# A change to a kernel

A Trainium2 kernel in raw Bass. Each change is traced through the code before it is run; then its result is given, and at the end why.

## The inputs

From the reference program:

~~~python
kernel_name = 'mk_gnn_ffn_d2_gnn_r16_6e0166'
~~~

The reference program's inputs, by name, type and shape:

~~~text
x: float32 [6250, 256]
src: int32 [100000]
dst: int32 [100000]
edge_attr_64: float32 [100000, 64]
edge_weight: float32 [100000]
L0_gnn_w_self: float32 [256, 256]
L0_gnn_w_neigh: float32 [256, 256]
L0_ffn_sW1: float32 [256, 256]
L0_ffn_sb1: float32 [256]
L0_ffn_sW2: float32 [256, 128]
L0_ffn_sb2: float32 [128]
L0_ffn_sW3: float32 [128, 256]
L0_ffn_sb3: float32 [256]
L0_ffn_eW1: float32 [4, 256, 128]
L0_ffn_eb1: float32 [4, 128]
L0_ffn_eW2: float32 [4, 128, 64]
L0_ffn_eb2: float32 [4, 64]
L0_ffn_eW3: float32 [4, 64, 256]
L0_ffn_eb3: float32 [4, 256]
L0_ffn_gW: float32 [256, 4]
L0_ffn_gb: float32 [4]
L1_gnn_u: float32 [64, 128]
L1_gnn_W1: float32 [448, 512]
L1_gnn_b1: float32 [512]
L1_gnn_W2: float32 [512, 256]
L1_gnn_b2: float32 [256]
L1_ffn_Wg: float32 [8, 256]
L1_ffn_bg: float32 [8]
L1_ffn_W1: float32 [8, 1024, 256]
L1_ffn_b1: float32 [8, 1024]
L1_ffn_W2: float32 [8, 256, 1024]
L1_ffn_b2: float32 [8, 256]
~~~

## The kernel

This version passes the check below. Parts that the changes do not touch are left out, as marked.

~~~python
import concourse.bass as bass
from concourse import mybir
from contextlib import ExitStack
import itertools
import math
P = 128
D = 256
N = 6250
NT = -(-N // P)
NP = NT * P
G = 7
NG = NT // G
E = 100000
RUN = 4
NC = -(-E // (P * RUN)) * RUN
# ... lines 16 to 18 left out
RUNS = NC // RUN
# ... lines 20 to 29 left out
STEP4 = 16
HALF4 = 4
NI4 = -(-(-(-E // (P * RUN)) + NT - 1) // STEP4) * STEP4
# ... lines 33 to 42 left out
ITEMS4 = tuple((c1 - c0) // RUN + NT - 1 for c0, c1 in SEGMENTS)
NL = sum(ITEMS4)
ITS4 = NL // STEP4
ITS4_FIRST = ITEMS4[0] // STEP4
assert ITS4 * STEP4 + HALF4 == NL and max(ITEMS4) <= IJ * P
# ... lines 48 to 51 left out
EA = 64
ER = EA + 2
RING = 8
# ... lines 55 to 74 left out
ds = bass.ds
class Chain:
    def __init__(self, engine, sem, base=0):
        self.engine, self.sem, self.base, self.n = engine, sem, base, 0
    def add(self, instruction):
        self.n += 1
        instruction.then_inc(self.sem, 1)
    def sync(self):
        self.engine.wait_ge(self.sem, self.base + self.n)
def wide(v, n):
    return v[:, :].unsqueeze(2).to_broadcast([P, G, n])
# ... lines 86 to 102 left out
def build(nc, a, out):
# ... lines 104 to 110 left out
    with ctx:
# ... lines 112 to 117 left out
        psum = ctx.enter_context(nc.psum_tensor("psum", [P, 8, 512], f32))
        ident = sb("ident", [P, P])
        iota_r = sb("iota_r", [P, P])
# ... lines 121 to 127 left out
        acc = sb("acc", [P, NB, D], f32)
# ... lines 129 to 183 left out
        def top_two(own, gt, g1, rev, n):
            for v, o, eq, sc, key, src in (("v1", "o1", "eq", "sc", "k1", "g"), ("v2", "o2", "eq2", "sc2", "k2", "g2")):
# ... lines 186 to 192 left out
                own.add(nc.vector.tensor_tensor(gt[sc][:, :, :], gt[eq][:, :, :], rev[:, 0:n].unsqueeze(1).to_broadcast([P, G, n]), ALU.mult))
# ... lines 194 to 205 left out
        with ExitStack() as ph:
# ... lines 207 to 209 left out
            rows = sb("rows", [P, SLOTS * RUN, D], f32, ph)
            shared = sb("shared", [P, 5 * QJ * P], f32, ph)
            hot = shared[:, 0:RING * RUN * P].rearrange("p (u c n) -> p u c n", u=RING, c=RUN)
            raw_f = shared[0:QC, 0:3 * QJ * P].rearrange("p (n j e) -> p n j e", n=3, j=QJ)
            raw_i = shared[0:QC, 3 * QJ * P:5 * QJ * P].bitcast(i32).rearrange("p (n j e) -> p n j e", n=2, j=QJ)
            idx = sb("idx", [P, SLOTS * RUN], i32, ph)
# ... lines 216 to 257 left out
            kept = psum[:, RING - 2:RING, :].rearrange("p b n -> p (b n)")
            mask, iota_p = kept[:, 0:NC], kept[:, NC:NC + P]
            rank, pos = dst_f, sb("pos", [P, NC], f32, ph)
            def bank(u):
                return u if u < RING - 2 else u - AHEAD
            def evicted(u):
                return u + 1 + AHEAD if bank(u) in (RING - 2 - AHEAD, RING - 1 - AHEAD) else u + 1
# ... lines 265 to 272 left out
            with nc.Block() as block:
                @block.sync
                def _(sp):
# ... lines 276 to 293 left out
                    sp.dma_start(item_d.unsqueeze(0), row4_i[:, :, :]).then_inc(s_rst, 16)
                    sp.wait_ge(s_rst, 16)
                @block.gpsimd
                def _(pool):
                    own = Chain(pool, s_const)
# ... lines 299 to 322 left out
                    def gathers(it, first):
                        for u in range(SLOTS):
# ... lines 325 to 327 left out
                            if not first:
                                done = pool.value_load(row_i[0:1, 3, ds((it - 1) * SLOTS + u, 1)], min_val=1, max_val=NI4 + RING)
                                pool.wait_ge(s_mm, done)
                                alone(pool)
                            for c in range(u * RUN, (u + 1) * RUN):
# ... lines 333 to 351 left out
                def _(act):
                    act.wait_ge(s_own, 2)
                    act.wait_ge(s_const, 7)
                    act.dma_start(xd_d[NX * CAP:NX * CAP + SPARE * P, :].rearrange("(r p) d -> p r d", p=P),
                                  zero[:, :].unsqueeze(1).to_broadcast([P, SPARE, ED])).then_inc(s_xdz, 16)
# ... lines 357 to 374 left out
                    def indices(part, first):
                        c0, c1 = IDX_PARTS[part] * RUN, IDX_PARTS[part + 1] * RUN
# ... lines 377 to 394 left out
                    def weigh(it, u):
                        act.wait_ge(s_const, 1)
                        act.wait_ge(s_gat[u], it * (16 * RUN) + 16 * RUN)
                        for c in range(RUN):
                            row = rows[:, u * RUN + c, :]
                            last = nc.scalar.activation(row, row, ACT.Copy, scale=w_c[:, ds((it * SLOTS + u) * RUN + c, 1)])
                        last.then_inc(s_got, 1)
                    with act.Fori(0, COUNT_ITS) as it:
                        for u in range(SLOTS):
                            weigh(it, u)
                            if u + 1 in IDX_PARTS:
                                indices(IDX_PARTS.index(u + 1) - 1, (it + 1) * (SLOTS * RUN))
                            source_count(it * SLOTS + u + 1)
                    with act.Fori(COUNT_ITS, ITS - 1) as it:
                        for u in range(SLOTS):
                            weigh(it, u)
                            if u + 1 in IDX_PARTS:
                                indices(IDX_PARTS.index(u + 1) - 1, (it + 1) * (SLOTS * RUN))
# ... lines 413 to 416 left out
                def _(dve):
                    own = Chain(dve, s_own)
                    dve.sem_inc(s_acc, RING)
# ... lines 420 to 422 left out
                    own.add(nc.vector.tensor_copy(iota_r[:, :], iota_i[:, :]))
# ... lines 424 to 478 left out
                    def item_tables(runs_per_item, first, end):
# ... lines 480 to 494 left out
                        own.add(nc.vector.tensor_tensor(geq[:, :, :], iend[:, 0:NT].unsqueeze(1).to_broadcast([P, IJ, NT]),
                                                        item_f[:, :].unsqueeze(2).to_broadcast([P, IJ, NT]), ALU.is_le))
# ... lines 497 to 502 left out
                        own.add(nc.vector.tensor_tensor(prod[:, :, :], geq[:, :, :],
                                                        ddif[:, :].unsqueeze(1).to_broadcast([P, IJ, NT]), ALU.mult))
# ... lines 505 to 519 left out
                    item_tables(P * RUN, 0, RUNS)
                    own.add(nc.vector.tensor_scalar(sev_i[:, :], tab[:, 1, :], 9363.0, None, ALU.mult))
                    own.add(nc.vector.tensor_tensor(upto[:, :, :], item_f[:, :].unsqueeze(2).to_broadcast([P, IJ, NB]),
                                                    c0_i[:, 0:NB].unsqueeze(1).to_broadcast([P, IJ, NB]), ALU.subtract))
# ... lines 524 to 528 left out
                    own.add(nc.vector.tensor_tensor(upto[:, :, :], upto[:, :, :], ni[:, :].unsqueeze(1).to_broadcast([P, IJ, NB]), ALU.min))
# ... lines 530 to 532 left out
                    own.add(nc.vector.tensor_scalar(tab[:, 2, :], tab[:, 2, :], float(RUN), None, ALU.mult))
                    own.add(nc.vector.tensor_scalar(tab[:, 1, :], tab[:, 1, :], 1.0, None, ALU.add))
                    own.add(nc.vector.tensor_scalar(tab[:, 3, :], tab[:, 3, :], float(RING), None, ALU.add))
# ... lines 536 to 543 left out
                    own.add(nc.vector.tensor_copy(iota_p, iota_r[:, :]))
# ... lines 545 to 552 left out
                    def onehots(i, u, run):
                        dve.wait_ge(s_mm, i + 1)
                        nc.vector.scalar_tensor_tensor(
                            hot[:, u, :, :], iota_p.unsqueeze(1).to_broadcast([P, RUN, P]), tile_b0[:, ds(i, 1)],
                            dst_c[:, ds((run - 1) * RUN, RUN)].unsqueeze(2).to_broadcast([P, RUN, P]), ALU.add, ALU.is_equal).then_inc(s_hot, 1)
                    def products(first, half):
                        tiles = table(0, first + half * AHEAD)
                        runs = table(1, first + half * AHEAD + AHEAD)
                        for k in range(AHEAD):
                            u = half * AHEAD + k
                            onehots(first + u + AHEAD, (u + AHEAD) % RING, runs[k])
                            dve.wait_ge(s_mm, first + u + RING + 1)
                            dve.wait_ge(s_acc, first + u + RING)
                            there = acc[:, ds(tiles[k], 1), :].squeeze(1)
                            nc.vector.tensor_tensor(there, there, psum[:, bank(u), 0:D], ALU.add).then_inc(s_acc, 1)
# ... lines 568 to 570 left out
                    with dve.Fori(0, FIRST // RING) as it:
                        for half in range(2):
                            products(it * RING, half)
                    dve.wait_ge(s_acc, RING + FIRST)
# ... lines 575 to 583 left out
                    for n, (c0, c1) in enumerate(SEGMENTS):
# ... lines 585 to 589 left out
                        item_tables(P * RUN, c0 // RUN, c1 // RUN)
# ... lines 591 to 597 left out
                    with dve.Fori(FIRST // RING, UNTIL // RING) as it:
                        def ranks(r):
                            n = (it - FIRST // RING) * RANKS + r
# ... lines 601 to 610 left out
                        products(it * RING, 0)
                        ranks(0)
                        ranks(1)
                        products(it * RING, 1)
# ... lines 615 to 618 left out
                    with dve.Fori(UNTIL // RING, NI_A // RING) as it:
                        for half in range(2):
                            products(it * RING, half)
                @block.tensor
                def _(pe):
                    pe.sem_inc(s_mm, RING)
# ... lines 625 to 646 left out
                    for j in range(IJ):
                        nc.tensor.matmul(psum[:, 7, j * P:(j + 1) * P], tab[:, 0, j:j + 1].to_broadcast([P, P]), ident[:, :], start=True, stop=True)
# ... lines 649 to 651 left out
                    def products(it):
                        for half in range(2):
                            at = it * RING + half * AHEAD
                            slots = nc.values_load_multi_w_load_instructions(
                                row_i[0:1, 2, ds(at, AHEAD)], [mybir.EngineType.PE], min_val=0, max_val=(SLOTS - 1) * RUN,
                                skip_runtime_bounds_check_because="a slot is a run's number modulo SLOTS")[1]
                            for k in range(AHEAD):
                                u = half * AHEAD + k
                                pe.wait_ge(s_hot, it * RING + u + 1)
                                pe.wait_ge(s_acc, it * RING + evicted(u))
                                run = pe.value_load(row_i[0:1, 1, ds(at + k, 1)], min_val=1, max_val=RUNS)
                                pe.wait_ge(s_got, run)
                                for c in range(RUN):
                                    last = nc.tensor.matmul(psum[:, bank(u), 0:D], hot[:, u, c, :], rows[:, ds(slots[k] + c, 1), :].squeeze(1),
                                                            start=c == 0, stop=c == RUN - 1)
                                last.then_inc(s_mm, 1)
                    with pe.Fori(0, FIRST // RING) as it:
# ... lines 669 to 672 left out
                        last = nc.tensor.matmul(psum[:, 1, n * P:n * P + NB], upper[:, :], cnt[:, n, :], start=True, stop=True)
                    last.then_inc(s_off, 1)
                    for n in range(len(SEGMENTS)):
                        pe.wait_ge(s_tab, 2 + n)
                        in_rows(2 + n, (0, 1)).then_inc(s_tabT, 1)
                    pe.wait_ge(s_row, 2)
                    with pe.Fori(FIRST // RING, NI_A // RING) as it:
                        products(it)
        s_v5 = sem("l1_variance")
        s_sd5 = sem("l1_deviation")
        s_ln5 = sem("l1_rstd")
        s_a5 = sem("l1_rows")
        s_t5 = sem("l1_transposed")
        s_tc5 = sem("l1_columns")
        s_h5 = sem("l1_hidden_products")
        s_hc5 = sem("l1_hidden")
        s_hx = sem("l1_part_moved")
        flat = acc[:, :, :].rearrange("p b d -> p (b d)")
        sums = flat[:, 0:NB * P].rearrange("p (b n) -> p b n", b=NB)
        spare = flat[:, NB * P:NB * D]
        with ExitStack() as ph3:
            w_self = sb("w_self", [P, 2, D], f32, ph3)
            w_neigh = sb("w_neigh", [P, 2, D], f32, ph3)
            w1 = sb("w1", [P, 2, 6, P], f32, ph3)
            b1 = sb("b1", [P, 6], f32, ph3)
            w2s = sb("w2s", [P, 2, P], f32, ph3)
            w2e = sb("w2e", [P, 4, P // 2], f32, ph3)
            b2 = sb("b2", [P, 3], f32, ph3)
            w3 = sb("w3", [P, 3, D], f32, ph3)
            b3 = sb("b3", [5, D], f32, ph3)
            gw = sb("gw", [P, 2, 4], f32, ph3)
            gb = sb("gb", [1, 4], f32, ph3)
            pair = sb("pair", [4, 2, P], f32, ph3)
            rev = sb("rev", [P, 8], f32, ph3)
            rev_i = sb("rev_i", [P, 8], i32, ph3)
            xs = sb("xs", [P, G, 2 * D], f32, ph3)
            tT = sb("tT", [P, 4, 4, P], f32, ph3)
            ss = sb("ss", [P, G], f32, ph3)
            nrm = sb("nrm", [P, G], f32, ph3)
            rn = sb("rn", [P, G], f32, ph3)
            ln = {n: sb("ln_" + n, s, f32, ph3) for n, s in
                  (("stats", [P, G, 6]), ("mv", [P, G, 2]), ("sd", [P, G]), ("rstd", [P, G]), ("nmr", [P, G]), ("nil", [P, 4]))}
            yT = sb("yT", [P, 2, G * P], f32, ph3)
            h1 = sb("h1", [P, 6, G * P], f32, ph3)
            h2 = sb("h2", [P, 3, G * P], f32, ph3)
            gt = {n: sb("gt_" + n, [P, G, 4], f32, ph3) for n in ("l", "e", "g", "eq", "sc", "o1", "g2", "eq2", "sc2", "o2")}
            g1 = {n: sb("g1_" + n, [P, G], f32, ph3) for n in ("m", "s", "r", "v1", "k1", "v2", "k2", "d", "x", "t", "w1", "w2")}
            cf = sb("cf", [P, G, 5], f32, ph3)
            cfT = sb("cfT", [5, G * P], f32, ph3)
            gw1 = sb("gw1", [P, 2, 4, P], f32, ph3)
            aggT = sums[0:EA + 1, :, :]
            rows4 = spare[:, 0:STEP4 * RUN * ER].rearrange("p (u c f) -> p u c f", u=STEP4, c=RUN)
            tables = spare[:, STEP4 * RUN * ER:STEP4 * RUN * ER + 3 * NL].rearrange("p (n i) -> p n i", n=3)
# ... lines 726 to 731 stand in the diff
            s_prd = sem("l1_products")
            s_add = sem("l1_added")
            s_row4 = [sem(f"l1_rows_loaded{u}") for u in range(STEP4)]
            s_deg = sem("l1_degrees_in_psum")
            s_deg_in = sem("l1_degrees_moved")
            s_w3 = sem("weights")
            s_own3 = sem("l0_vector_own")
            s_c3 = sem("l0_constants")
            s_a = sem("l0_normalised")
            s_t1 = sem("l0_transposed")
            s_t1c = sem("l0_columns")
            s_gnn = sem("l0_gnn_products")
            s_ss = sem("l0_squares")
            s_nrm = sem("l0_norms")
            s_v3 = sem("l0_variance")
            s_sd3 = sem("l0_deviation")
            s_ln3 = sem("l0_rstd")
            s_y = sem("l0_ffn_rows")
            s_t2 = sem("l0_ffn_transposed")
            s_yT = sem("l0_ffn_columns")
            s_h1 = sem("l0_hidden1_products")
            s_h1c = sem("l0_hidden1")
            s_h2 = sem("l0_hidden2_products")
            s_h2c = sem("l0_hidden2")
            s_lg = sem("l0_logits")
            s_mx = sem("l0_shifted")
            s_ex = sem("l0_exponentials")
            s_df = sem("l0_gate_gap")
            s_ex2 = sem("l0_gate_ratio")
            s_cf = sem("l0_coefficients")
            s_cT = sem("l0_coefficients_transposed")
            s_cTc = sem("l0_coefficient_columns")
            s_gbr = sem("l0_gates_spread")
            s_h2g = sem("l0_hidden2_gated")
            s_y3 = sem("l0_ffn_products")
            s_x2 = sem("l0_rows_done")
            with nc.Block() as block:
                @block.sync
                def _(sp):
                    attr = a["attr"].rearrange("(p c) f -> p c f", p=P)
                    for dst, src in (
                        (gw1[:, :, :, :], a["g_W1"][0:D, :].rearrange("(c p) (m n) -> p c m n", p=P, n=P)),
                        (w_self[:, :, :], a["w_self"].rearrange("(c p) n -> p c n", p=P)),
                        (w_neigh[:, :, :], a["w_neigh"].rearrange("(c p) n -> p c n", p=P)),
                        (w1[:, :, 0:2, :], a["sW1"].rearrange("(c p) (m n) -> p c m n", p=P, n=P)),
                        (w2s[:, :, :], a["sW2"].rearrange("(c p) n -> p c n", p=P)),
                        (w2e[:, :, :], a["eW2"].rearrange("e p n -> p e n")),
                        (w3[:, 0, :], a["sW3"]),
                        (w3[:, 1:3, :], a["eW3"].rearrange("(q e) k n -> (e k) q n", q=2)),
                        (b3[0:4, :], a["eb3"]),
                        (b3[4:5, :], a["sb3"].unsqueeze(0)),
                        (gw[:, :, :], a["gW"].rearrange("(c p) n -> p c n", p=P)),
                        (gb[:, :], a["gb"].unsqueeze(0)),
                        (b1[:, 0:2], a["sb1"].rearrange("(m p) -> p m", p=P)),
                        (b1[:, 2:6], a["eb1"].rearrange("e p -> p e")),
                        (b2[:, 0:1], a["sb2"].unsqueeze(1)),
# ... lines 788 to 798 left out
                    sp.wait_ge(s_add, RING + NL)
                    sp.dma_start(degrees_d.unsqueeze(0), aggT[EA:EA + 1, :, :]).then_inc(s_deg_in, 16)
# ... lines 801 to 804 left out
                def _(pool):
                    own = Chain(pool, s_c3)
# ... lines 807 to 868 left out
                def _(act):
# ... lines 870 to 932 left out
                    def runs_of(first, count):
                        return nc.values_load_multi_w_load_instructions(
                            items4[1:2, ds(first, count)], [mybir.EngineType.Activation], min_val=0, max_val=NC // RUN - 1,
                            skip_runtime_bounds_check_because="a run's number is clamped to its segment's last")[1]
                    def load(it, u, run):
                        act.wait_ge(s_prd, it * STEP4 + u + 1)
                        act.dma_start(rows4[:, u, :, :], edges_d[ds(run * (P * RUN), P * RUN), :].rearrange(
                            "(p c) f -> p c f", c=RUN)).then_inc(s_row4[u], 16)
                    def loads(it):
                        for half in range(2):
                            runs = runs_of(it * STEP4 + half * RING, RING)
                            for k in range(RING):
                                load(it, half * RING + k, runs[k])
# ... lines 946 to 951 left out
                    runs = runs_of(ITS4 * STEP4, HALF4)
                    for u in range(HALF4):
                        load(ITS4, u, runs[u])
                @block.tensor
                def _(pe):
# ... lines 957 to 960 left out
                    with pe.Fori(0, NG) as g:
# ... lines 962 to 1008 left out
                                                     start=c == 0, stop=False)
                                last = nc.tensor.matmul(psum[:, 0, k * 4:k * 4 + 4], ones[0:1, :], gb[:, :], start=False, stop=True)
                            return last
                        hidden1(0)
                        logits(range(0, 4))
                        hidden1(1)
                        logits(range(4, G)).then_inc(s_lg, 1)
                        for m in range(2, 6):
                            hidden1(m)
                        pe.wait_ge(s_h1c, g * 6 + 5)
                        halves_of(4, 0, lambda c: w2s[:, c, :], lambda c: h1[:, c, :]).then_inc(s_h2, 1)
                        for q in range(2):
                            if q:
                                pe.wait_ge(s_h2c, g * 3 + 1)
                            else:
                                pe.wait_ge(s_h1c, g * 6 + 6)
                            for n, (c0, c1) in enumerate(HALVES):
                                for c in range(2):
                                    last = nc.tensor.matmul(psum[c * (P // 2):(c + 1) * (P // 2), 6 - 2 * q + n, 0:c1 - c0],
                                                            w2e[:, 2 * q + c, :], h1[:, 2 + 2 * q + c, c0:c1], start=True, stop=True)
                            last.then_inc(s_h2, 1)
                        pe.wait_ge(s_cf, g + 1)
                        for n, (c0, c1) in enumerate(HALVES):
                            for k in range(c0 // P, c1 // P):
                                last = nc.tensor.transpose(psum[0:5, n, k * P - c0:(k + 1) * P - c0], cf[:, k, :], ident[:, :])
                        last.then_inc(s_cT, 1)
                        pe.wait_ge(s_cTc, g + 1)
                        for q in range(2):
                            for n, (c0, c1) in enumerate(HALVES):
                                last = nc.tensor.matmul(psum[:, 2 * q + n, 0:c1 - c0], pair[:, q, :], cfT[0:4, c0:c1], start=True, stop=True)
                            last.then_inc(s_gbr, 1)
                        pe.wait_ge(s_h2c, g * 3 + 3)
                        pe.wait_ge(s_h2g, g * 2 + 2)
                        for ks in FOURS:
                            for k in ks:
                                there = psum[:, 4 + k // 2, k % 2 * D:(k % 2 + 1) * D]
                                for m in range(3):
                                    nc.tensor.matmul(there, h2[:, m, k * P:(k + 1) * P], w3[:, m, :], start=m == 0, stop=False)
                                last = nc.tensor.matmul(there, cfT[:, k * P:(k + 1) * P], b3[:, :], start=False, stop=True)
                            last.then_inc(s_y3, 1)
                        for r, ks in enumerate(FOURS):
                            pe.wait_ge(s_a5, g * 2 + r + 1)
                            for k in ks:
                                for c in range(2):
                                    at = k % 2 * D + c * P
                                    last = nc.tensor.transpose(psum[:, k // 2, at:at + P], xs[:, k, c * P:(c + 1) * P], ident[:, :])
                            last.then_inc(s_t5, 1)
                        pe.wait_ge(s_tc5, g * 2 + 2)
                        for m in range(4):
                            if m >= 2:
                                pe.wait_ge(s_hc5, g * 4 + m)
                            halves_of(4 + 2 * (m % 2), m, lambda c: gw1[:, c, m, :], lambda c: yT[:, c, :]).then_inc(s_h5, 1)
                    pe.wait_ge(s_hc5, NG * 4 + 1)
# ... lines 1062 to 1070 stand in the diff
                        for u in range(STEP4):
                            products(it, u)
                    for u in range(HALF4):
                        products(ITS4, u)
                    pe.wait_ge(s_deg_in, 32)
                    nc.tensor.transpose(psum[:, HALF4, 0:NB], degrees[:, :], ident[0:NB, 0:NB]).then_inc(s_deg, 1)
                @block.vector
                def _(dve):
                    dve.wait_ge(s_c3, 7)
                    nc.vector.tensor_copy(rev[:, :], rev_i[:, :]).then_inc(s_own3, 1)
                    with dve.Fori(0, NG) as g:
                        own = Chain(dve, s_own3, 1 + g * DENSE0_OWN)
                        def turned(bank, ks):
                            here = banks(bank + ks[0] // 2, len(ks) * D).rearrange("p (k c n) -> p c k n", c=2, n=P)
                            there = yT[:, :, ks[0] * P:(ks[-1] + 1) * P].rearrange("p c (k n) -> p c k n", n=P)
                            return nc.vector.tensor_copy(there, here)
                        for j, ks in enumerate(PAIRS):
                            dve.wait_ge(s_t1, g * 4 + j + 1)
                            if j >= 2:
                                dve.wait_ge(s_gnn, g * 4 + j - 1)
                            u = ks[0] % 4
                            nc.vector.tensor_copy(tT[:, u:u + len(ks), :, :].rearrange("p k c n -> p (k c n)"),
                                                  banks(4 + u, len(ks) * 4 * P)).then_inc(s_t1c, 1)
                        dve.wait_ge(s_nrm, g + 1)
                        own.add(nc.vector.tensor_scalar(nrm[:, :], nrm[:, :], 1e-12, None, ALU.max))
                        own.sync()
                        own.add(nc.vector.reciprocal(rn[:, :], nrm[:, :]))
                        own.sync()
                        for k in range(G):
                            x = xr[:, ds(g * G + k, 1), :].squeeze(1)
                            last = nc.vector.scalar_tensor_tensor(x, psum[:, k // 2, k % 2 * D:(k % 2 + 1) * D], rn[:, k:k + 1], x,
                                                                  ALU.mult, ALU.add)
                        own.add(last)
                        own.sync()
                        normalise(dve, own, xr, g, ln, s_v3, s_sd3, s_ln3)
                        for r, ks in enumerate(FOURS):
                            dve.wait_ge(s_t2, g * 2 + r + 2)
                            turned(4, ks).then_inc(s_yT, 1)
                        dve.wait_ge(s_lg, g + 1)
                        logits = psum[:, 0, 0:4 * G].rearrange("p (k e) -> p k e", e=4)
                        own.add(nc.vector.tensor_reduce(g1["m"][:, :], logits, AX.X, ALU.max))
                        own.sync()
                        nc.vector.tensor_tensor(gt["l"][:, :, :], logits, wide(g1["m"], 4), ALU.subtract).then_inc(s_mx, 1)
                        dve.wait_ge(s_ex, g + 1)
                        own.add(nc.vector.tensor_reduce(g1["s"][:, :], gt["e"][:, :, :], AX.X, ALU.add))
                        own.sync()
                        own.add(nc.vector.reciprocal(g1["r"][:, :], g1["s"][:, :]))
                        own.sync()
                        own.add(nc.vector.tensor_tensor(gt["g"][:, :, :], gt["e"][:, :, :], wide(g1["r"], 4), ALU.mult))
                        own.sync()
                        top_two(own, gt, g1, rev, 4)
                        nc.vector.tensor_tensor(g1["d"][:, :], g1["v2"][:, :], g1["v1"][:, :], ALU.subtract).then_inc(s_df, 1)
                        dve.wait_ge(s_ex2, g + 1)
                        two_weights(own, g1)
                        nc.vector.tensor_tensor(gt["g2"][:, :, :], gt["o1"][:, :, :], wide(g1["w1"], 4), ALU.mult)
                        own.add(nc.vector.tensor_tensor(gt["e"][:, :, :], gt["o2"][:, :, :], wide(g1["w2"], 4), ALU.mult))
                        own.sync()
                        nc.vector.tensor_tensor(cf[:, :, 0:4], gt["g2"][:, :, :], gt["e"][:, :, :], ALU.add).then_inc(s_cf, 1)
                        dve.wait_ge(s_cT, g + 1)
                        nc.vector.tensor_copy(cfT[:, :], banks(0, G * P)[0:5, :]).then_inc(s_cTc, 1)
                        for q in range(2):
                            dve.wait_ge(s_gbr, g * 2 + q + 1)
                            dve.wait_ge(s_h2c, g * 3 + q + 2)
                            nc.vector.tensor_tensor(h2[:, 1 + q, :], h2[:, 1 + q, :], banks(2 * q, G * P), ALU.mult).then_inc(s_h2g, 1)
                        for r, ks in enumerate(FOURS):
                            dve.wait_ge(s_y3, g * 2 + r + 1)
                            x = xr[:, ds(g * G + ks[0], len(ks)), :].rearrange("p k d -> p (k d)")
                            nc.vector.tensor_tensor(x, banks(4 + 2 * r, len(ks) * D), x, ALU.add).then_inc(s_x2, 1)
                        dve.wait_ge(s_x2, g * 2 + 2 + 1)
                        normalise(dve, own, xr, g, ln, s_v5, s_sd5, s_ln5)
                        for r, ks in enumerate(FOURS):
                            dve.wait_ge(s_t5, g * 2 + r + 1)
                            turned(0, ks).then_inc(s_tc5, 1)
                        assert own.n == DENSE0_OWN, own.n
                    dve.sem_inc(s_add, RING)
                    own = Chain(dve, s_own4)
                    dve.wait_ge(s_a, NG * len(PAIRS))
                    dve.wait_ge(s_hx, NG * 16 + 1)
# ... lines 1149 to 1160 stand in the diff
                    def add(it, u, tile):
# ... lines 1162 to 1168 stand in the diff
                            skip_runtime_bounds_check_because="a tile's number is a count of at most NB - 1 buckets")[1]
                    with dve.Fori(0, ITS4) as it:
                        for quarter in range(4):
                            tiles = tiles_of(it * STEP4 + quarter * HALF4)
                            for k in range(HALF4):
                                u = quarter * HALF4 + k
                                if quarter < 3:
                                    onehots(it, u + HALF4)
                                else:
                                    onehots(it + 1, k)
                                add(it, u, tiles[k])
                    tiles = tiles_of(ITS4 * STEP4)
                    for u in range(HALF4):
                        add(ITS4, u, tiles[u])
                    dve.wait_ge(s_deg, 1)
                    nc.vector.tensor_scalar(rcount[:, :], psum[:, HALF4, 0:NB], 1.0, None, ALU.max).then_inc(s_own4, 1)
                    dve.wait_ge(s_own4, own.n + 1)
                    nc.vector.reciprocal(rcount[:, :], rcount[:, :]).then_inc(s_own4, 1)
        early.close()
        run0 = sb("run0", [P, NX])
        run6 = sb("run6", [P, NX])
        weights = ctx.enter_context(ExitStack())
        fw2 = sb("fw2", [P, NX, HX // P, D], f32, weights)
        fb1 = sb("fb1", [P, NX, HX // P], f32, weights)
        s_w7 = sem("moe_weights")
        s_n7 = sem("moe_counts")
        s_o7 = sem("moe_offsets")
        s_pl7 = sem("moe_places")
        s_free = sem("moe_dispatch_done")
        s_pad = sem("moe_filled")
        s_sum = sem("rows_stored_out")
        s_dp = [sem(f"moe_slot_moved{k}") for k in range(G)]
        with ExitStack() as ph6:
            gw1e = spare[0:EA, 3 * G * ED + D:3 * G * ED + D + 4 * P].rearrange("p (m n) -> p m n", m=4)
            u0 = sb("u0", [P, 1], f32, ph6)
            gb1 = sb("gb1", [P, 4], f32, ph6)
            hbias = sb("hbias", [P, 4], f32, ph6)
            gw2 = sb("gw2", [P, 4, D], f32, ph6)
            gb2 = spare[:, 3 * G * ED:3 * G * ED + D]
            fg = sb("fg", [P, 2, NX], f32, ph6)
            fbg = spare[:, 3 * G * ED + D + 4 * P + 0 * NX:3 * G * ED + D + 4 * P + 1 * NX]
            rev5 = spare[:, 3 * G * ED + D + 4 * P + 1 * NX:3 * G * ED + D + 4 * P + 2 * NX]
            rev5_i = spare[:, 3 * G * ED + D + 4 * P + 2 * NX:3 * G * ED + D + 4 * P + 3 * NX].bitcast(i32)
            spread = sb("spread", [P, G, P], f32, ph6)
            xs6 = spare[:, 0:3 * G * ED].rearrange("p (u k d) -> p u k d", u=3, k=G)
            token = sb("token", [P, NT], i32, ph6)
            hx5 = sb("hx5", [P, 4, G * P], f32, ph6)
            h5 = sb("h5", [P, 4, G * P], f32, ph6)
            gw1u = h5[:, :, 0:P]
            yT5 = sb("yT5", [P, 2, 2, P], f32, ph6)
            ln6 = {n: sb("ln6_" + n, s, f32, ph6) for n, s in
                   (("stats", [P, G, 6]), ("mv", [P, G, 2]), ("sd", [P, G]), ("rstd", [P, G]), ("nmr", [P, G]), ("nil", [P, 4]))}
            gt5 = {n: sb("gt5_" + n, [P, G, NX], f32, ph6) for n in ("g", "eq", "sc", "o1", "g2", "eq2", "sc2", "o2")}
# ... lines 1222 to 1301 left out
            with nc.Block() as block:
                @block.sync
                def _(sp):
                    with nc.allow_non_contiguous_dma(reason="a few hundred biases"):
                        for dst, src in (
                            (gw1e[:, :, :], a["g_W1"][D:D + EA, :].rearrange("p (m n) -> p m n", n=P)),
                            (gw1u, a["g_W1"][D + EA:D + EA + P, :].rearrange("p (m n) -> p m n", n=P)),
                            (u0[:, :], a["g_u"][0, :].unsqueeze(1)),
# ... lines 1310 to 1376 left out
                def _(pool):
# ... lines 1378 to 1383 left out
                    def bias(g):
                        x = xr[:, ds(g * G, G), :]
                        pool.tensor_tensor(x, x, gb2[:, :].unsqueeze(1).to_broadcast([P, G, D]), ALU.add).then_inc(s_c5, 1)
# ... lines 1387 to 1542 left out
                def _(pe):
# ... lines 1544 to 1547 left out
                    def reciprocals(g):
                        pe.wait_ge(s_a5, A5_BASE + g + 1)
                        for n, (c0, c1) in enumerate(HALVES):
                            nc.tensor.matmul(psum[0:EA, n, 0:c1 - c0], ones[:, 0:EA], spread[:, c0 // P:c1 // P, :].rearrange("p k n -> p (k n)"),
                                             start=True, stop=True).then_inc(s_t5, 1)
                    def hidden(g):
                        pe.wait_ge(s_tc5, T5_BASE + g * 2 + 2)
                        pe.wait_ge(s_x3, g * G)
                        for q in range(8):
# ... lines 1557 to 1559 left out
                            mean = aggT[0:EA, ds(g * G + c0 // P, (c1 - c0) // P), :].rearrange("p k n -> p (k n)")
# ... lines 1561 to 1691 left out
                def _(dve):
                    own = Chain(dve, s_own5)
# ... lines 1694 to 1699 left out
                    def node_columns(g):
                        for n, (c0, c1) in enumerate(HALVES):
                            dve.wait_ge(s_t5, T5_BASE + g * 2 + n + 1)
                            mean = aggT[0:EA, ds(g * G + c0 // P, (c1 - c0) // P), :]
                            nc.vector.tensor_tensor(mean, mean, psum[0:EA, n, 0:c1 - c0].rearrange("p (k n) -> p k n", n=P), ALU.mult).then_inc(s_tc5, 1)
# ... lines 1705 to 1733 left out
                        nc.vector.scalar_tensor_tensor(ln6["nmr"][:, :], ln6["mv"][:, :, 0], -1.0, ln6["rstd"][:, :],
                                                       ALU.mult, ALU.mult).then_inc(s_ln6, 1)
                    def gates(g):
                        dve.wait_ge(s_lg6, g + 1)
                        nc.vector.tensor_tensor(gt5["g"][:, :, :], psum[:, 2, 0:NX * G].rearrange("p (k e) -> p k e", e=NX),
                                                fbg[:, :].unsqueeze(1).to_broadcast([P, G, NX]), ALU.add).then_inc(s_gl6, 1)
                        dve.wait_ge(s_gl6, g + 2)
                        top_two(own, gt5, g5, rev5, NX)
                        nc.vector.tensor_tensor(g5["d"][:, :], g5["v2"][:, :], g5["v1"][:, :], ALU.subtract).then_inc(s_df6, 1)
                        dve.wait_ge(s_ex6, g + 1)
                        two_weights(own, g5)
                        own.add(nc.vector.tensor_copy(xs6[:, g % 3, :, D].bitcast(i32), token[:, ds(g * G, G)]))
                        own.add(nc.vector.tensor_tensor(gt5["sc"][:, :, :], gt5["o1"][:, :, :], wide(g5["w1"], NX), ALU.mult))
                        own.add(nc.vector.tensor_tensor(gt5["sc2"][:, :, :], gt5["o2"][:, :, :], wide(g5["w2"], NX), ALU.mult))
                        own.add(nc.vector.tensor_tensor(both6[:, :, :], gt5["o1"][:, :, :], gt5["o2"][:, :, :], ALU.add))
                        own.sync()
                        nc.vector.tensor_reduce(cnt6[:, :], both6[:, :, :].rearrange("p t e -> p e t"), AX.X, ALU.add).then_inc(s_n7, 1)
                        own.add(nc.vector.tensor_tensor(xs6[:, g % 3, :, D + 1:ED], gt5["sc"][:, :, :], gt5["sc2"][:, :, :], ALU.add))
                    def places(g):
                        dve.wait_ge(s_o7, g + 1)
                        own.add(nc.vector.tensor_tensor(bas6[:, :], psum[:, 3, NX:2 * NX], run6[:, :], ALU.add))
                        own.sync()
                        own.add(nc.vector.tensor_tensor(run6[:, :], psum[:, 3, 0:NX], run6[:, :], ALU.add))
                        for e in range(NX):
                            own.add(nc.vector.tensor_tensor_scan(pos6[:, :, e], both6[:, :, e], both6[:, :, e], bas6[:, e:e + 1], ALU.add, ALU.bypass))
                        own.sync()
                        for n, of in enumerate(("o1", "o2")):
                            own.add(nc.vector.tensor_tensor(sel6[:, n, :, :], gt5[of][:, :, :], pos6[:, :, :], ALU.mult))
                        own.sync()
                        for n in range(2):
                            own.add(nc.vector.tensor_reduce(pl6[:, n, :], sel6[:, n, :, :], AX.X, ALU.add))
                        own.sync()
                        nc.vector.tensor_copy(id6[:, g % 3, :, :], pl6[:, :, :]).then_inc(s_pl7, 1)
                        own.sync()
                    own.sync()
                    node_columns(0)
                    add_parts(0)
                    node_columns(1)
                    node_sums(0, range(G))
                    for g in range(1, NG):
                        deviations(g - 1)
                        add_parts(g)
                        if g + 1 < NG:
                            node_columns(g + 1)
                        if g >= 2:
                            gates(g - 2)
                        node_sums(g, range(4))
                        if g >= 2:
                            places(g - 2)
                        node_sums(g, range(4, G))
                    deviations(NG - 1)
                    gates(NG - 2)
                    places(NG - 2)
                    gates(NG - 1)
                    places(NG - 1)
                    own = Chain(dve, s_own4, 4)
                    nc.vector.memset(zero8[:, 0:D], 0.0).then_inc(s_n7, 1)
                    nc.vector.memset(zero8[:, D + 1:ED], 0.0).then_inc(s_n7, 1)
                    own.add(nc.vector.tensor_scalar(part_f[:, :], part_i[:, :], 1.0, None, ALU.add))
                    own.add(nc.vector.tensor_tensor(nb_f[:, :], run6[:, :], run0[:, :], ALU.subtract))
                    own.sync()
                    own.add(nc.vector.tensor_tensor(pad_f[:, :], part_f[:, :], run6[:, :], ALU.add))
                    own.add(nc.vector.tensor_copy(nb_i[:, :], nb_f[:, :]))
                    own.sync()
                    nc.vector.tensor_copy(pad_i[:, :], pad_f[:, :]).then_inc(s_pl7, 1)
                    own.add(nc.vector.tensor_scalar(nb_s[:, :], nb_i[:, :], 8, None, ALU.arith_shift_right))
                    own.add(nc.vector.tensor_copy(off_f[:, :], off_i[:, :]))
                    own.add(nc.vector.memset(end8[:, :, 0:1], 0.0))
                    own.add(nc.vector.memset(used8[:, NX:NX + 1], 0.0))
                    own.sync()
                    own.add(nc.vector.tensor_copy(more8[:, :], nb_s[:, :]))
                    own.sync()
                    own.add(nc.vector.tensor_tensor_scan(jump8[:, 0, :], more8[:, :], more8[:, :], 0.0, ALU.add, ALU.bypass))
                    own.sync()
                    own.add(nc.vector.tensor_scalar(end8[:, 0, 1:NX + 1], jump8[:, 0, :], float(NWIDE), float(W), ALU.min, ALU.mult))
                    own.sync()
                    own.add(nc.vector.tensor_tensor(used8[:, 0:NX], end8[:, 0, 1:NX + 1], end8[:, 0, 0:NX], ALU.subtract))
                    own.sync()
                    own.add(nc.vector.tensor_tensor(nb_f[:, :], nb_f[:, :], used8[:, 0:NX], ALU.subtract))
                    own.add(nc.vector.tensor_scalar(jump8[:, 0, :], used8[:, 0:NX], -1.0, float(CAP), ALU.mult, ALU.add))
                    own.add(nc.vector.tensor_tensor(jump8[:, 1, :], used8[:, 1:NX + 1], used8[:, 0:NX], ALU.subtract))
                    own.sync()
                    own.add(nc.vector.tensor_scalar(nb_i[:, :], nb_f[:, :], float(P - 1), None, ALU.add))
                    own.sync()
                    own.add(nc.vector.tensor_scalar(nb_s[:, :], nb_i[:, :], 7, None, ALU.arith_shift_right))
                    own.sync()
                    own.add(nc.vector.tensor_scalar(more8[:, :], nb_s[:, :], float(P), None, ALU.mult))
                    own.sync()
                    own.add(nc.vector.tensor_tensor_scan(end8[:, 1, 1:NX + 1], more8[:, :], more8[:, :], 0.0, ALU.add, ALU.bypass))
                    own.add(nc.vector.scalar_tensor_tensor(jump8[:, 1, :], jump8[:, 1, :], float(CAP), more8[:, :], ALU.add, ALU.subtract))
                    own.sync()
                    def kinds():
                        return ((0, 0, NWIDE + 2), (1, NWIDE + 2, NTAB))
                    for k, a0, a1 in kinds():
                        own.add(nc.vector.tensor_tensor(ge8[:, a0:a1, :], end8[0:1, k, 1:NX + 1].unsqueeze(1).to_broadcast([1, a1 - a0, NX]),
                                                        off_f[:, a0:a1].unsqueeze(2).to_broadcast([1, a1 - a0, NX]), ALU.is_le))
                    own.sync()
                    own.add(nc.vector.tensor_reduce(row_b[:, :], ge8[:, :, 0:NX - 1], AX.X, ALU.add))
                    own.sync()
                    own.add(nc.vector.tensor_copy(etab[:, :], row_b[:, :]))
                    for k, a0, a1 in kinds():
                        own.add(nc.vector.tensor_tensor(ge8[:, a0:a1, :], ge8[:, a0:a1, :],
                                                        jump8[0:1, k, :].unsqueeze(1).to_broadcast([1, a1 - a0, NX]), ALU.mult))
                    own.sync()
                    own.add(nc.vector.tensor_reduce(row_b[:, :], ge8[:, :, :], AX.X, ALU.add))
                    own.add(nc.vector.tensor_scalar(off_f[:, NWIDE + 2:NTAB], off_f[:, NWIDE + 2:NTAB], used8[0:1, 0:1], None, ALU.add))
                    own.sync()
                    own.add(nc.vector.tensor_tensor(row_b[:, :], off_f[:, :], row_b[:, :], ALU.add))
                    own.sync()
                    own.add(nc.vector.tensor_copy(rtab[:, :], row_b[:, :]))
                    own.sync()
                    dve.sem_inc(s_tab, 1)
# ... lines 1846 to 1930 left out
~~~

## The check

Each version is built for the chip and then run in the instruction-level simulator with its race detector on. The run must end, and the outputs must be finite and agree with the reference within bounds. A version can fail by a data race, a semaphore race, a deadlock, NaN or inf, wrong values, a read of memory that it has not written, or a refusal by the build. The simulator fills memory that was never written with NaN and refuses most reads of bytes that still belong to an earlier tile.

## Change 1, to the kernel above

~~~diff
--- before.py
+++ after.py
@@ -726,6 +726,11 @@
             items4, tile_bi, tile_b = tables[0:2, 0, :].bitcast(i32), tables[:, 1, :].bitcast(i32), tables[:, 2, :]
             degrees = spare[0:NB, STEP4 * RUN * ER + 3 * NL:STEP4 * RUN * ER + 3 * NL + P]
             hot4 = h1[:, :, :].rearrange("p m n -> p (m n)")[:, 0:RING * RUN * P].rearrange("p (u c n) -> p u c n", u=RING, c=RUN)
+            iota4 = psum[:, RING - 1, 0:P]
+            def bank4(u):
+                return u % RING if u % RING < RING - 1 else u % RING - HALF4
+            def freed4(u):
+                return u + 1 + HALF4 if bank4(u) == RING - 1 - HALF4 else u + 1
             LANDED = tuple(tuple(sum(16 * EACH for b in range(c1 // EACH) if b % TURNS == turn) for turn in range(TURNS)) for c0, c1 in SEGMENTS)
             s_own4 = sem("later_vector_own")
             s_one = sem("l1_onehot_ready")
@@ -1062,9 +1067,9 @@
                     pe.sem_inc(s_prd, STEP4)
                     def products(it, u):
                         pe.wait_ge(s_one, it * STEP4 + u + 1)
-                        pe.wait_ge(s_add, it * STEP4 + u + 1)
+                        pe.wait_ge(s_add, it * STEP4 + freed4(u))
                         for c in range(RUN):
-                            last = nc.tensor.matmul(psum[0:EA + 1, u % RING, 0:P], rows4[:, u, c, 0:EA + 1], hot4[:, u % RING, c, :],
+                            last = nc.tensor.matmul(psum[0:EA + 1, bank4(u), 0:P], rows4[:, u, c, 0:EA + 1], hot4[:, u % RING, c, :],
                                                     start=c == 0, stop=c == RUN - 1)
                         last.then_inc(s_prd, 1)
                     with pe.Fori(0, ITS4) as it:
@@ -1149,12 +1154,13 @@
                     own.add(nc.vector.memset(aggT[:, :, :], 0.0))
                     dve.wait_ge(s_rst, 48)
                     own.add(nc.vector.tensor_scalar(tile_b[:, :], tile_bi[:, :], float(P), None, ALU.mult))
+                    own.add(nc.vector.tensor_copy(iota4, iota_r[:, :]))
                     own.sync()
                     def onehots(it, u):
                         dve.wait_ge(s_row4[u], it * 16 + 16)
                         dve.wait_ge(s_prd, STEP4 - RING + it * STEP4 + u + 1)
                         nc.vector.scalar_tensor_tensor(
-                            hot4[:, u % RING, :, :], iota_r[:, :].unsqueeze(1).to_broadcast([P, RUN, P]), tile_b[:, ds(it * STEP4 + u, 1)],
+                            hot4[:, u % RING, :, :], iota4.unsqueeze(1).to_broadcast([P, RUN, P]), tile_b[:, ds(it * STEP4 + u, 1)],
                             rows4[:, u, :, EA + 1:EA + 2].bitcast(i32).to_broadcast([P, RUN, P]), ALU.add, ALU.is_equal).then_inc(s_one, 1)
                     for u in range(HALF4):
                         onehots(0, u)
@@ -1162,7 +1168,7 @@
                         dve.wait_ge(s_prd, STEP4 + it * STEP4 + u + 1)
                         dve.wait_ge(s_add, RING + it * STEP4 + u)
                         there = aggT[:, ds(tile, 1), :].squeeze(1)
-                        nc.vector.tensor_tensor(there, there, psum[0:EA + 1, u % RING, 0:P], ALU.add).then_inc(s_add, 1)
+                        nc.vector.tensor_tensor(there, there, psum[0:EA + 1, bank4(u), 0:P], ALU.add).then_inc(s_add, 1)
                     def tiles_of(first):
                         return nc.values_load_multi_w_load_instructions(
                             items4[0:1, ds(first, HALF4)], [mybir.EngineType.DVE], min_val=0, max_val=NB - 1,
~~~

### Trace

1. Hunks in the diff's order.
 - Hunk 1 adds `iota4 = psum[:, RING - 1, 0:P]` (bank 7, columns 0 to 127), `bank4` and `freed4`.
 - Hunk 2 (PE) changes the `s_add` wait from `u + 1` to `freed4(u)`, and the output bank from `u % RING` to `bank4(u)`.
 - Hunk 3 (DVE) adds `own.add(nc.vector.tensor_copy(iota4, iota_r[:, :]))` on the chain over `s_own4`, and makes `onehots` read `iota4` in place of `iota_r`.
 - Hunk 4 (DVE) makes `add` read `bank4(u)`.

2. Bank map. `bank4(u)` gives 0 to 6 for u % 8 below 7, and 7 - 4 = 3 for u % 8 equal to 7. So u = 3, 7, 11, 15 all use bank 3, and no product reaches bank 7. Both PE and `add` call the same function, so writer and reader agree on every item.

3. Question: does a product overwrite bank 3 before the previous sum has been read? `s_add` starts at RING = 8, and stands at 8 + i + 1 after add i.
 - Item 3 waits for 8, which is met at the start, and bank 3 has no earlier user in this loop.
 - Item 7 waits for 7 + 1 + 4 = 12, which is add 3 done.
 - Item 11 waits for 16, which is add 7.
 - Item 19 (it = 1, u = 3) waits for 16 + 8 = 24, which is add 15.
 - Item 4 waits for 5, met at once; item 12 waits for 13, which is add 4, the last user of bank 4.
 - In the tail, u = 3 waits for ITS4*16 + 8, which is add ITS4*16 - 1.
 The line `pe.wait_ge(s_add, it * STEP4 + freed4(u))` covers each reuse.

4. Question: can the tighter wait close a cycle? DVE issues `onehots` for items 0 to 3, then alternates onehots(i+4) and add(i). onehots(i+4) waits for `s_prd` at i + 13, which is product i - 4. add(i) waits for product i. Product i needs onehots(i), issued four adds earlier, and at most add(i-4). Every dependency points to an earlier item. For product 7: onehots(7) is issued before add(3), add(3) waits for product 3, and product 3 waits only for 8. There is no hang.

5. Operand rules. The copy writes fp32 to PSUM from SBUF, which VectorE may do. The `scalar_tensor_tensor` now has one PSUM tensor (`iota4`), one SBUF tensor (`rows4`) and a pointer scalar. The Trainium skill's PSUM page limits a VectorE instruction to one tensor input from PSUM and excludes pointer scalars from that count, so this is legal. Columns 0 to 127 of bank 7 are fully written before they are read.

6. Bank 7 before the copy: `halves_of(4 + 2 * (m % 2), ...)` for m = 3 can use banks 6 and 7 in the last dense group. DVE waits for `s_hx` at NG*16 + 1 before the memset and the copy. That semaphore counts moved parts, and `hot4` over `h1` needs the same completion. The lines that evict the bank and raise `s_hx` are left out, so this order is not fully shown; nothing printed contradicts it. The final transpose writes bank 4 after `s_deg_in` reaches 32, which follows all the adds.

7. Neighbours of the added copy on DVE. `own.sync()` follows it and waits for base 0 + n. Before the change n was 2 (the `aggT` memset and the `tile_b` multiply); now n is 3. The wait for 3 therefore covers the copy before `onehots` reads `iota4`.

8. Question: who else counts `s_own4`? At the end of the block, the `rcount` max increments it, `dve.wait_ge(s_own4, own.n + 1)` follows `own.n` and now waits for 4, and the reciprocal increments it again. The total was 2 + 1 + 1 = 4. It is now 3 + 1 + 1 = 5.

9. The later block holds `own = Chain(dve, s_own4, 4)`. Its base is the literal 4, which matched the old total exactly. No hunk touches that line. From here the semaphore holds 5 when the chain assumes 4, and every `sync` asks for one completion fewer than were issued.

10. Trip through that chain. `part_f` is add 1 and `nb_f` is add 2, and `own.sync()` waits for 4 + 2 = 6. The semaphore starts at 5, so the completion of `part_f` alone makes 6. `nb_f` may still be in flight. Then `pad_f` reads `part_f`, which is done, and `tensor_copy(nb_i, nb_f)` reads `nb_f` with no wait that covers its write.

11. A sharper case follows. `own.add(nc.vector.tensor_copy(more8[:, :], nb_s[:, :]))` is followed by `own.sync()`, then by `tensor_tensor_scan(jump8[:, 0, :], more8[:, :], more8[:, :], ...)`. The target is met by the increment before the copy's own, so the scan may start while `more8` is being written. The same holds from `jump8` to `end8`, and from `end8` to `used8`. The Trainium skill's Vector page states that the drain does not make a same-engine read-after-write safe, so queue order does not close this.

12. Could another increment restore the count? An extra one would only raise the value further, since the base is a lower threshold. A clear of the semaphore between the blocks is not printed, and in the passing code the literal 4 equals the count carried across, so no clear fits. The waits still pass, only early, so this is not a hang. All increments come from DVE in order, so the fault is an uncovered data access and not an ambiguous semaphore.

13. Weighing. The PSUM rotation, the `freed4` thresholds and the operand rules hold. The added `own.add` moves the final value of `s_own4` from 4 to 5 while the later chain keeps base 4, so its syncs release one instruction early on every schedule. The race detector should find an unordered read after write on VectorE, first at `nb_f` into `nb_i` or at `more8` into the scan. Stale table values would be a possible second effect. The forecast is a data race.

Verdict before the run: it fails with a data race (chance of passing: 5 in 100).

### Result

The version failed with a data race.

~~~text
RaceCondition: Single-core race (core 0)
READ(acc) without proper synchronization with prior op WRITE(acc) which is DVE instruction #2618, but this READ is only synchronized with DVE instructions through #2617.
Prior Instruction I-10391 : DVE TensorTensor out=[dt.float32@acc_set+3145:[[12800, 128], [1, 8]]] in=[dt.float32@run6_set:[[8, 128], [1, 8]], dt.float32@run0_set:[[8, 128], [1, 8]]] op=AluOpType.subtract  update:S[later_vector_own]++1
Current Instruction I-10394 : DVE TensorCopy out=[dt.int32@acc_set+3161:[[12800, 128], [1, 8]]] in=[dt.float32@acc_set+3145:[[12800, 128], [1, 8]]]  update:S[later_vector_own]++1
~~~

## Trying a fix

Steps 8 to 10 found this fault. The read by I-10394 is `nb_f` into `nb_i`, and the unordered write by I-10391 is the `nb_f` subtraction, DVE #2618; the wait covers only #2617. A repair must make the later chain's base the five increments that `later_vector_own` now carries.

~~~diff
--- before.py
+++ after.py
@@ -1793,5 +1793,5 @@
                     gates(NG - 1)
                     places(NG - 1)
-                    own = Chain(dve, s_own4, 4)
+                    own = Chain(dve, s_own4, 5)
                     nc.vector.memset(zero8[:, 0:D], 0.0).then_inc(s_n7, 1)
                     nc.vector.memset(zero8[:, D + 1:ED], 0.0).then_inc(s_n7, 1)
~~~

Three chained adds, the `rcount` max and the reciprocal make five, so with base 5 every `sync` of the later chain asks for exactly the completions issued, and `nb_f` is covered before `nb_i` reads it. The risk is another literal count of `s_own4` in a left-out line, on this or another engine, which would still release one early, or a bank 7 conflict that the first fault hid. The printed lines show neither, so a pass is likely. Chance of passing: 82 in 100.

The patched version passed the check.

The run confirms base 5 in the simulator; the patched version was not run on a chip. The patch cures the order and gives up nothing of the change, whose rotation and `iota4` stay. The cause's "must make the later chain's base the five increments" is too strong: counting the copy on another semaphore, with its own wait, would keep base 4.

## Why change 1 failed

The rule that decides the case is in the code: `Chain.sync` waits for `self.base + self.n`, so the base has to equal the count carried in. Before the change that count was 2 + 2 = 4. The Trainium skill's Vector page reports stale reads between two consecutive Vector ops with no semaphore, and that a semaphore or one intervening op removed them. In the reported pair `pad_f` intervenes; `more8` and its scan are adjacent, so a chip may be exposed there.

The trace in hindsight. The forecast was right, and steps 8 to 10 decided it.

Step 4 has two false phrases. In "product 3 waits only for 8", 8 is its `s_add` value; it also waits for `s_one` at 4. "Every dependency points to an earlier item" leaves out that add(i) waits for product i and product i for onehots(i), both of the same item. It also leaves out that onehots(i + 4), of a later item, stands before add(i) in DVE's queue. The absence of a cycle still holds, since onehots(i) is issued before add(i), and onehots(i + 4) waits on `s_prd` only for product i - 4 and on a row load that itself waits only for product i - 12.

The other counts recompute: 8, 12, 16 and 24 in step 3, i + 13 in step 4, 3 in step 7. In step 11 the `more8` sync waits for 13, which the eight earlier increments reach from 5.

Step 6 rested on left-out lines for the eviction of bank 7 and for `s_hx`. The patched version passes with `iota4` and `freed4` unchanged, which settles these doubts for the simulator alone.

To carry over. When a change adds or removes a counted instruction on a semaphore that a later block continues from a literal base, recount the value carried over and compare it with that base. A base that is too low lets every later wait pass early.
